# A change to a kernel

A Trainium2 kernel in raw Bass. Each change is traced through the code before it is run; then its result is given, and at the end why.

## The inputs

From the reference program:

~~~python
kernel_name = 'mk_decoder_postln_d1_seqx_r4_9b294b'
~~~

The reference program's inputs, by name, type and shape:

~~~text
x: float32 [4, 512, 256]
ctx_1024: float32 [4, 512, 256]
mask_Bx1x1xS2_ff0: float32 [4, 1, 1, 512]
L0_attn_Wq: float32 [256, 256]
L0_attn_bq: float32 [256]
L0_attn_Wk: float32 [256, 256]
L0_attn_bk: float32 [256]
L0_attn_Wv: float32 [256, 256]
L0_attn_bv: float32 [256]
L0_attn_Wg: float32 [256, 1]
L0_attn_bg: float32 [1]
L0_xattn_Wq: float32 [256, 256]
L0_xattn_bq: float32 [256]
L0_xattn_Wk: float32 [256, 256]
L0_xattn_bk: float32 [256]
L0_xattn_Wv: float32 [256, 256]
L0_xattn_bv: float32 [256]
L0_xattn_Wo: float32 [256, 256]
L0_xattn_bo: float32 [256]
L0_ffn_clip_x: float32 [1]
L0_ffn_clip_down: float32 [1]
L0_ffn_w_gate: float32 [704, 256]
L0_ffn_w_up: float32 [704, 256]
L0_ffn_w_down: float32 [256, 704]
~~~

## The kernel

This version passes the check below. Parts that the changes do not touch are left out, as marked.

~~~python
import math
from contextlib import ExitStack
import numpy as np
import concourse.bass as bass
from concourse import mybir
F32 = mybir.dt.float32
BF16 = mybir.dt.bfloat16
F16 = mybir.dt.float16
I32 = mybir.dt.int32
ALU = mybir.AluOpType
ACT = mybir.ActivationFunctionType
AX = mybir.AxisListType
P = 128
B, S, H = 4, 512, 256
NH, DH = 16, 16
I = 704
HC = H // P
CH = NH // HC
NT = S // P
GH = 4
NG = NH // GH
TG = GH * NT
VC = 32
IT = -(-I // P)
ISZ = [min(P, I - P * i) for i in range(IT)]
PARTS = 3
SPLIT_Q = (0, 1, 2, 0, 1, 0)
SPLIT_K = (0, 0, 0, 1, 1, 2)
SK = len(SPLIT_Q) * DH
SM = SK + PARTS * GH
RING = 4
MUL_KT = (0, 2)
DVE_LAG, ACT_LAG, POOL_LAG = 2, 1, 1
NP = 8
QMAX = 127.0
MAGIC = 12582912.0
LN_SHIFT = 43
EPS = 1e-5
LOW = -3.0e38
SCALE = 1.0 / math.sqrt(DH)
FT = B * S // P
TC = B * S // 512
STACK_DMAS = 2 * PARTS
class Step:
    def __init__(self, p1, shift, p2, norm, fetch, stacks):
        self.p1, self.shift, self.p2, self.norm, self.fetch, self.stacks = p1, shift, p2, norm, fetch, stacks
        self.items = [[] for _ in range(TG)]
def expand(task):
    what, rest = task[0], task[1:]
    if what in ("q", "k"):
        jobs = [(what, *rest, c) for c in range(HC)]
        return [j for job in jobs for j in (job, ("middle", *job), ("low", *job))]
    if what == "v":
        return [(what, *rest, i) for i in range(NT // 2)]
    if what == "gate":
        return [("gate", *rest, 0), ("gates", *rest), ("diagonals", *rest), ("gate", *rest, 1), ("reach", *rest)]
    if what == "pens":
        return [("pen", rest[0], t, k) for t in rest[1] for k in range(PEN_OPS)]
    if what == "lpB":
        return [("lpB", *rest, kt) for kt in range(NT)]
    if what == "residual":
        return [("x1sum", *rest, t) for t in range(NT)] + [("x1stats", *rest, t) for t in range(NT)]
    if what == "ln1":
        return [("x1", *rest, t) for t in range(NT)] + [("x1T", *rest, c) for c in range(HC)]
    if what == "wo":
        return [("c2T", *rest, c) for c in range(HC)] \
            + [("wo", *rest, i) for i in range(NT // 2)] \
            + [("x2stats", *rest, t) for t in range(NT)]
    if what == "ln2":
        return [("x2", *rest, t) for t in range(NT)] + [("x2max", *rest)]
    if what == "wprep":
        jobs = [("wscale", *rest)]
        if rest[0] < 2:
            return jobs + [("wround", *rest, it) for it in range(IT)] + [("wturn", *rest, c) for c in range(HC)]
        return jobs + [("wround", *rest, c) for c in range(HC)] + [("wturn", *rest, i) for i in range(3)]
    return [task]
QUIET_SLOTS = (0, 1, 4, 5, 8, 9, 12, 13)
LONG_SLOTS = (1, 5, 9, 13)
def long_job(job):
    return job[0] in ("q", "k", "v", "wo") or job[0] == "gate" and job[2] == 0
def make_plan():
    groups = [("s", 0, g) for g in range(NG)]
    for b in range(1, B):
        groups += [("s", b, g) for g in range(NG)] + [("c", b - 1, g) for g in range(NG)]
    groups += [("c", B - 1, g) for g in range(NG)]
    steps = []
    def add(group=None, tasks=(), at=(), fetch=(), stacks=None):
        p1 = None if group is None else groups.index(group)
        last = steps[-1] if steps else None
        if stacks is None:
            stacks = [p1 + 1] if p1 is not None and p1 + 1 < len(groups) else []
        s = Step(p1, last and last.p1, last and last.shift, last and last.p2, list(fetch), list(stacks))
        if s.shift is not None:
            at = [(0, ("shift", s.shift, 0)), (0, ("shift", s.shift, 1)), (1, ("shift", s.shift, 2)),
                  (1, ("shift", s.shift, 3)), (7, ("m", s.shift)), (8, ("load_m", s.shift))] + list(at)
        if s.norm is not None:
            at = [(2, ("last_context", s.norm, 0)), (3, ("last_context", s.norm, 1)), (4, ("oT", s.norm)),
                  (6, ("norm", s.norm))] + list(at)
        for slot, job in at:
            s.items[slot].append(job)
        for lo, hi, task in tasks:
            jobs, after = expand(task), lo
            for k, job in enumerate(jobs):
                slot = max(after, min(hi, lo + k * (hi - lo + 1) // len(jobs)))
                if job[0] in BANK_JOBS:
                    near = [i for i in (LONG_SLOTS if long_job(job) else QUIET_SLOTS)
                            if slot <= i <= slot + 3 and not any(j[0] in BANK_JOBS for j in s.items[i])]
                    slot = near[0] if near else slot
                    after = min(slot + 1, TG - 1)
                s.items[slot].append(job)
# ... lines 111 to 115 left out
    add(("s", 0, 0), stacks=[2, 3], fetch=[("xT", 1), ("cT", 0), ("xres", 0), ("mask", 0), ("xres", 1), ("masks", 1)],
        tasks=[(1, 4, ("v", "s", 0)), (6, 15, ("lpB", 0))])
    add(("s", 0, 1), stacks=[], at=[(15, ("mask_col",))], tasks=[(0, 5, ("gate", 1)), (4, 15, ("q", "s", 1)), (7, 15, ("pens", 1, (0,)))])
    add(("s", 0, 2), stacks=[], tasks=[(1, 11, ("k", "s", 1)), (0, 15, ("pens", 1, (1, 2)))])
    add(("s", 0, 3), at=[(14, ("ln", 1))], tasks=[(0, 13, ("pens", 1, (3,)))])
    add(("s", 1, 0), tasks=[(1, 11, ("k", "c", 0)), (8, 14, ("v", "c", 0))])
    add(("s", 1, 1), at=[(4, ("lpB", 1, 0)), (8, ("lpB", 1, 1)), (12, ("lpB", 1, 2)), (13, ("v", "s", 1, 0))])
    add(("s", 1, 2), at=[(0, ("lpB", 1, 3)), (4, ("v", "s", 1, 1))], fetch=[("xT", 2)], tasks=[(6, 9, ("residual", 0)), (12, 15, ("ln1", 0))])
    add(("s", 1, 3), tasks=[(1, 6, ("q", "c", 0)), (7, 8, ("mask", 0)), (8, 14, ("gate", 2))])
    add(("c", 0, 0), fetch=[("cT", 1)], tasks=[(0, 15, ("pens", 2, (0, 1)))])
    add(("c", 0, 1), tasks=[(2, 13, ("q", "s", 2)), (0, 15, ("pens", 2, (2, 3)))])
    add(("c", 0, 2), tasks=[(0, 10, ("k", "s", 2)), (8, 15, ("residual", 1))])
    add(("c", 0, 3), at=[(0, ("ln", 2))], tasks=[(5, 14, ("v", "s", 2)), (15, 15, ("mask", 1)), (0, 0, ("x1bias", 0)), (2, 13, ("ln1", 1))])
    for b in range(2, B):
        more = b < B - 1
# ... lines 131 to 153 left out
PEN_OPS = 7
PROLOGUE = expand(("gate", 0)) \
# ... lines 156 to 160 left out
BANK_JOBS = ("q", "k", "v", "gate", "lpB", "x1T", "c2T", "wo", "wturn", "m", "norm")
def every_job(steps):
    return PROLOGUE + [job for s in steps for slot in s.items for job in slot]
def decoder_layer(nc, a, out):
# ... lines 165 to 169 left out
    def last_self(b):
        return groups.index(("s", b, NG - 1))
    def last_cross(b):
        return groups.index(("c", b, NG - 1))
    with ExitStack() as whole:
        def sem(name):
            return whole.enter_context(nc.semaphore(name))
        ps = whole.enter_context(nc.psum_tensor("ps", [P, 8, 512], F32))
        MAX_BANKS, EXP_BANKS, PV_BANK, SIDE_BANKS = (0, 1), (2, 3, 4), 5, (6, 7)
        parts_d = {(x, w): nc.dram_tensor(f"parts_{x}{w}", (B, HC, PARTS, DH, CH, S), BF16, kind="Internal").ap()
                   for x in "qk" for w in "sc"}
        def sb(name, shape, dt, ctx=whole):
            return ctx.enter_context(nc.sbuf_tensor(name, shape, dt))
# ... lines 183 to 205 left out
        W = {n: sb("w_" + n, [P, HC, H], F32, att) for n in ("qs", "ks", "vs", "qc", "kc", "vc", "o")}
# ... lines 207 to 215 left out
        QS = sb("QS", [P, RING, GH, S], BF16, att)
        KS = sb("KS", [P, RING, GH, S], BF16, att)
# ... lines 218 to 233 left out
        V = {w: sb("v_" + w, [P, NT, NH, VC], F32, att) for w in "sc"}
        probs = sb("probs", [P, NP, S], F32, att)
        unused = sb("unused", [P, 2, S], BF16, att)
        mx = sb("mx", [P, 2, NT, GH], F32, att)
        mrest = sb("mrest", [P, NT, GH], F32, att)
        mparts = sb("mparts", [P, NT, PARTS, GH], BF16, att)
        own_rows = sb("own_rows", [VC, GH], BF16, att)
        mT = sb("mT", [PARTS * GH, S], BF16, att)
        oT = sb("oT", [P, S], F32, att)
        rsum = sb("rsum", [P, NT, GH], F32, att)
        ctxt = {w: sb("ctx_" + w, [P, NT, H], F32, att) for w in "sc"}
# ... lines 245 to 248 left out
        w_int = sb("w_int", [P, IT, H], BF16, att)
        w_diag = dist[:, 0:H].bitcast(F32).rearrange("p (c n) -> p c n", c=HC)
        w_raws = [t[:, :, :].rearrange("p a b -> p (a b)") for t in (pen, lp)] \
            + [V["s"][:, :, :, :].rearrange("p a b c -> p (a b c)")]
        w_raw = [r[:, 0:IT * H].rearrange("p (a b) -> p a b", a=IT) for r in w_raws[0:2]]
        att.close()
        ffn = ExitStack()
        h_all = sb("h_all", [P, IT, B * S], F32, ffn)
        h_int = sb("h_int", [P, IT, B * S], BF16, ffn)
        xq = sb("xq", [P, FT, H], BF16, ffn)
        xqT = sb("xqT", [P, HC, B * S], BF16, ffn)
        x_round = sb("x_round", [P, FT, H], F32, ffn)
        silu = sb("silu", [P, 2, 512], F32, ffn)
        y = sb("y", [P, 2, NT, H], F32, ffn)
        f_scale = sb("f_scale", [P, 2 * IT], F32, ffn)
        out_row = sb("out_row", [P, H], F32, ffn)
        ffn.close()
        loaded = {n: sem("loaded_" + n) for n in ("gate", "qk", "v", "rest", "xT", "cT", "xres0", "xres1", "mask0", "mask1")}
        w_loaded = [sem(f"ffn_weight_loaded{n}") for n in range(3)]
        consts = sem("consts_made")
        biases = sem("biases_scaled")
        side_full = [sem("side_bank_full0"), sem("side_bank_full1")]
        side_free = [sem("side_bank_free0"), sem("side_bank_free1")]
        parts_made = [sem("parts_made0"), sem("parts_made1")]
        parts_stored = [sem("parts_stored0"), sem("parts_stored1")]
# ... lines 274 to 282 left out
        own_rows_made = sem("own_rows_made")
        shift_made = sem("shift_parts_made")
        shift_loaded = sem("shift_in_stack")
        exp_scores = sem("scores_for_exp")
# ... lines 287 to 305 left out
        w_quantised = sem("weight_quantised")
        f_top = sem("ffn_maxima")
        f_exp = sem("clip_exp")
        table_ready = sem("silu_table_loaded")
        f_bank = sem("ffn_maxima_moved")
        xq_made = sem("x_integers")
        xq_turned = sem("x_integers_in_psum")
        xqT_made = sem("x_integers_transposed")
        scales_made = sem("ffn_scales_made")
        gu_full = sem("gate_up_products")
        silu_made = sem("silu_made")
        h_made = sem("hidden_made")
        h_rounded = sem("hidden_rounded")
        h_clipped = sem("hidden_integers_clipped")
        h_ints = sem("hidden_integers")
        down_full = sem("down_products")
        y_scaled = sem("out_rows_scaled")
        y_summed = sem("out_rows_summed")
        shift_y_made = sem("out_row_shifts_made")
        y_made = sem("out_rows_made")
        out_stored = [sem("out_stored0"), sem("out_stored1")]
        def bank(u):
            return ps[:, SIDE_BANKS[u % 2], :]
        def bank_bf(u):
            return bank(u).bitcast(BF16)
        def before(eng, u):
            if u >= 2:
                eng.wait_ge(side_free[u % 2], u // 2)
        def full(eng, u):
            eng.wait_ge(side_full[u % 2], u // 2 + 1)
        def used(eng, *units):
            for bank_no in (0, 1):
                mine = [u // 2 + 1 for u in units if u % 2 == bank_no]
                if mine:
                    eng.wait_ge(side_free[bank_no], max(mine))
        def strip(t):
            return neg_abs[:, (NT - 1 - t) * P:(NT - 1 - t) * P + S]
        def norms_of(kind, b):
            return [unit[("norm", groups.index((kind, b, g)))] for g in range(NG)]
        log_kt = [kt for kt in range(NT) if kt not in MUL_KT]
        def logs(b, kt):
            return len(log_kt) * b + log_kt.index(kt) + 1
        def multiplied(n, kt):
            before_n = sum(k == "s" for k, _, _ in groups[:n])
            return GH * (len(MUL_KT) * before_n + MUL_KT.index(kt) + 1)
        slots = [(s, i) for s in steps for i in range(TG)]
        def slots_behind(lag):
            for k in range(len(slots) + lag):
                s, i = slots[k] if k < len(slots) else (None, None)
                before_s, before_i = slots[k - lag] if k >= lag else (None, None)
                yield s, i, before_s.items[before_i] if before_s else []
        def units_of(t):
            return [unit[job] for job in expand(t) if job in unit]
        def mask_row(b):
            return mask_rest[:, b - 1, :] if b else mask_row0[:, :]
        block = whole.enter_context(nc.Block())
        @block.sync
        def _(sp):
            def rows(w):
                return w.rearrange("(c p) n -> p c n", p=P)
            for what, pairs in (("gate", [(xT[:, :, :], rows(a["xT"][0])), (wg[:, :], a["Wg"]), (bg[:, :], a["bg"])]),
                                ("qk", [(W["qs"][:, :, :], rows(a["Wqs"])), (bias_qk[:, :, :], a["bqk"]),
                                        (W["ks"][:, :, :], rows(a["Wks"]))]),
                                ("v", [(W["vs"][:, :, :], rows(a["Wvs"])), (bias_v["s"][:, :], a["bvs"])])):
                for dst, src in pairs:
                    sp.dma_start(dst, src).then_inc(loaded[what], 16)
            def store_parts(jobs):
                for job in jobs:
                    if job[0] == "low":
                        what, kind, b, c = job[1:]
                        w = qk_at[job[1:]]
                        sp.wait_ge(parts_made[w % 2], w // 2 + 1)
                        sp.dma_start(parts_d[(what, kind)][b, c].rearrange("a d h n -> (d h) a n"),
                                     parts[:, w % 2, :, :]).then_inc(parts_stored[w % 2], 16)
# ... lines 380 to 406 left out
            def load_weight(n):
                src = a[("w_gate", "w_up", "w_down")[n]]
                if n == 2:
                    for c in range(HC):
                        sp.dma_start(w_raws[2][:, c * I:(c + 1) * I], src[c * P:(c + 1) * P, :])\
                            .then_inc(w_loaded[n], 16)
                else:
                    sp.dma_start(w_raw[n][:, 0:IT - 1, :], rows(src[0:P * (IT - 1), :])).then_inc(w_loaded[n], 16)
                    sp.dma_start(w_raw[n][0:ISZ[-1], IT - 1, :], src[P * (IT - 1):I, :]).then_inc(w_loaded[n], 16)
            def fetch(what, b):
                if what == "xT":
# ... lines 418 to 456 left out
            for tc in range(TC):
                sp.wait_ge(y_made, tc + 1)
                sp.dma_start(out[tc * 512:(tc + 1) * 512, :].rearrange("(t p) n -> p t n", p=P),
                             y[:, tc % 2, :, :]).then_inc(out_stored[tc % 2], 16)
            sp.wait_ge(out_stored[0], 16 * (TC // 2))
            sp.wait_ge(out_stored[1], 16 * (TC // 2))
        @block.gpsimd
        def _(pool):
            g = nc.gpsimd
            made = 0
            def const(ins):
                nonlocal made
                made += 1
                ins.then_inc(consts, 1)
                pool.wait_ge(consts, made)
            const(g.memset(ones_f[:, :], 1.0))
            const(g.memset(minus_half[:, :], -0.5))
# ... lines 474 to 488 left out
            def inverse_deviation():
                nonlocal norms
                norms += 1
                pool.wait_ge(var_made, norms)
                link(g.tensor_scalar(rstd[:, :], mv[:, :, 1], EPS, None, ALU.add))
                g.tensor_tensor(rstd[:, :], rstd[:, :], minus_half[:, :], ALU.pow).then_inc(rstd_made, 1)
            def link(ins):
                nonlocal chain
                chain += 1
                ins.then_inc(pool_step, 1)
                pool.wait_ge(pool_step, chain)
            def multiply(n, i):
                T = TG * n + i
                kt = i // GH
                if groups[n][2] == 0 and i % GH == 0:
                    used(pool, unit[("lpB", groups[n][1], kt)])
                pool.wait_ge(exp_done, T + 1)
                g.tensor_tensor(probs[:, T % NP, :], probs[:, T % NP, :], penT[:, MUL_KT.index(kt), :], ALU.mult)\
                    .then_inc(pen_applied, 1)
            def do(job):
                if job[0] in ("q", "k"):
                    w = qk_at[job]
                    used(pool, unit[job])
                    if w:
                        pool.wait_ge(parts_made[(w - 1) % 2], (w - 1) // 2 + 1)
                    g.tensor_tensor(rest[:, :], proj[:, w % 2, :], parts[:, w % 2, 0, :], ALU.subtract)\
                        .then_inc(rest_made, 1)
                elif job[0] == "low":
                    w = qk_at[job[1:]]
                    pool.wait_ge(middle_made, w + 1)
                    g.tensor_tensor(parts[:, w % 2, 2, :], rest[:, :], parts[:, w % 2, 1, :], ALU.subtract)\
                        .then_inc(parts_made[w % 2], 1)
                elif job[0] in ("x1stats", "x2stats") and job[2] == NT - 1:
                    inverse_deviation()
                elif job[0] == "x1bias":
                    used(pool, *[unit[("x1T", job[1], c)] for c in range(HC)])
                    pool.wait_ge(loaded["rest"], 16 * 8)
                    rows = x1[:, job[1] % 2, :, :]
                    g.tensor_tensor(rows, rows, bias_o[:, :].unsqueeze(1).broadcast_to((P, NT, H)), ALU.add)\
                        .then_inc(x1_biased, 1)
            for job in PROLOGUE:
                do(job)
            for s, i, items in slots_behind(POOL_LAG):
                if s is not None and s.p2 is not None and groups[s.p2][0] == "s" and i // GH in MUL_KT:
                    multiply(s.p2, i)
                for job in items:
                    do(job)
            for tc in range(TC):
                if tc < TC - 1:
                    pool.wait_ge(y_scaled, tc + 1)
                    rows = y[:, tc % 2, :, :]
                    g.tensor_tensor(rows, rows, x2[:, NT * tc:NT * tc + NT, :], ALU.add).then_inc(y_summed, 1)
                inverse_deviation()
                pool.wait_ge(rstd_made, norms)
                if tc:
                    pool.wait_ge(y_made, tc)
                g.tensor_tensor(shift_y[:, :], mv[:, :, 0], rstd[:, :], ALU.mult).then_inc(pool_step, 1)
                chain += 1
                pool.wait_ge(pool_step, chain)
                g.tensor_tensor(shift_y[:, :], shift_y[:, :], minus_one[:, :], ALU.mult).then_inc(shift_y_made, 1)
        @block.scalar
        def _(act):
            s_ = nc.scalar
            def copy_out(dst, src, u):
                return s_.activation(dst, src, ACT.Copy).then_inc(side_free[u % 2], 1)
            def do(job):
                what, u = job[0], unit.get(job)
                if u is not None and what not in ("v", "wo", "norm") and job != ("wturn", 2, 2):
                    full(act, u)
                if what in ("q", "k"):
# ... lines 559 to 565 left out
                    for dst in (proj[:, w % 2, :], parts[:, w % 2, 0, :]):
                        ins = s_.activation(dst, bank(u), ACT.Identity, bias=bias_qk[:, col, c:c + 1],
                                            scale=SCALE if what == "q" else 1.0)
                    ins.then_inc(side_free[u % 2], 1)
                elif what == "middle":
                    w = qk_at[job[1:]]
                    act.wait_ge(rest_made, w + 1)
                    s_.activation(parts[:, w % 2, 1, :], rest[:, :], ACT.Copy).then_inc(middle_made, 1)
                elif what == "gate":
                    b, i = job[1:]
# ... lines 576 to 582 left out
                elif what == "reach":
                    if job[1]:
                        act.wait_ge(pen_made, job[1])
                    act.wait_ge(gates_made, job[1] + 1)
                    s_.activation(reach[:, :], w_col[:, :], ACT.Exp, scale=math.log(S - 2.0)).then_inc(reach_exp, 1)
                elif what == "ln":
                    b = job[1]
                    act.wait_ge(pen_made, b + 1)
                    if b:
                        act.wait_ge(max_done, TG * (last_self(b - 1) + 1))
                        used(act, *units_of(("lpB", b - 1))[2:])
                    s_.activation(lp[:, :, :], pen[:, :, :], ACT.Ln, scale=2.0 ** LN_SHIFT).then_inc(lp_made, 1)
                elif what == "lpB":
                    b, kt = job[1:]
# ... lines 597 to 604 left out
                    else:
                        s_.activation(lpT_hi[:, log_kt.index(kt), :], bank(u), ACT.Copy).then_inc(lp_hi_made, 1)
                elif what == "x1T":
                    copy_out(x1T[:, job[2], :], bank(u), u)
# ... lines 609 to 620 left out
                elif what == "oT":
                    n = job[1]
                    act.wait_ge(pv_done, NT * (n + 1))
                    if n:
                        full(act, unit[("norm", n - 1)])
                    s_.activation(oT[:, :], ps[:, PV_BANK, :], ACT.Copy).then_inc(o_copied, 1)
                elif what == "wturn":
                    n, i = job[1:]
# ... lines 629 to 635 left out
            def exponential(n, i):
                kind, b, g = groups[n]
                T = TG * n + i
                act.wait_ge(exp_scores, T + 1)
                if i % GH == 0 and T >= NP:
                    act.wait_ge(pv_done, (T - NP) // GH + 1)
                if kind == "c" and i == 0:
                    act.wait_ge(mask_col_made, 1)
                bias = mask_col[:, b, i // GH:i // GH + 1] if kind == "c" else 0.0
                s_.activation(probs[:, T % NP, :], ps[:, EXP_BANKS[T % 3], :], ACT.Exp, bias=bias)\
                    .then_inc(exp_done, 1)
            act.wait_ge(gate_ready, 1)
            for job in PROLOGUE:
                do(job)
            act.wait_ge(loaded["rest"], 16 * 8)
            for s, i, items in slots_behind(ACT_LAG):
                if s is not None and s.p2 is not None:
                    exponential(s.p2, i)
                for job in items:
                    do(job)
            s_.activation(sig[:, :], clips[:, :], ACT.Exp, scale=-1.0).then_inc(f_exp, 1)
            act.wait_ge(f_exp, 1)
            s_.activation(table_call[:, :], clips[:, :], ACT.Silu).then_inc(table_ready, 1)
            for c in range(TC):
                act.wait_ge(xq_turned, c + 1)
                s_.activation(xqT[:, :, c * 512:(c + 1) * 512],
                              ps[:, 4 + c, :].bitcast(BF16).rearrange("p (c n) -> p c n", c=HC), ACT.Copy)\
                    .then_inc(xqT_made, 1)
            act.wait_ge(scales_made, 1)
            for n in range(IT * TC):
                it, m = n // TC, ISZ[n // TC]
                act.wait_ge(gu_full, n + 1)
                if n >= 2:
                    act.wait_ge(h_made, n - 1)
                s_.activation(silu[0:m, n % 2, :], ps[0:m, 2 * (n % 4), :], ACT.Silu, scale=f_scale[0:m, it:it + 1])\
                    .then_inc(silu_made, 1)
            def integers(tc):
                cols = slice(tc * 512, (tc + 1) * 512)
                for i, (lo, hi) in enumerate(H_GROUPS):
                    m = ISZ[lo]
                    act.wait_ge(h_rounded, len(H_GROUPS) * (tc - 1) + i + 1)
                    s_.activation(h_int[0:m, lo:hi, cols], h_all[0:m, lo:hi, cols], ACT.Copy, bias=-MAGIC)\
                        .then_inc(h_ints, 1)
            integers(1)
            for tc in range(TC):
                if tc + 2 < TC:
                    integers(tc + 2)
                act.wait_ge(shift_y_made, tc + 1)
                act.wait_ge(rstd_made, B * 2 + tc + 1)
                for t in range(NT):
                    ins = s_.activation(y[:, tc % 2, t, :], y[:, tc % 2, t, :], ACT.Identity,
                                        bias=shift_y[:, t:t + 1], scale=rstd[:, t:t + 1])
                ins.then_inc(y_made, 1)
        @block.vector
        def _(dve):
            v = nc.vector
            chain = 0
            norms = [0]
            def link(ins):
                nonlocal chain
                chain += 1
                ins.then_inc(dve_step, 1)
                dve.wait_ge(dve_step, chain)
            def shift_parts(n):
                m = mx[:, n % 2, :, :]
                return [lambda: v.tensor_scalar(mparts[:, :, 0, :], m, -1.0, None, ALU.mult),
                        lambda: v.scalar_tensor_tensor(mrest[:, :, :], m, -1.0, mparts[:, :, 0, :],
                                                       ALU.mult, ALU.subtract),
                        lambda: v.tensor_copy(mparts[:, :, 1, :], mrest[:, :, :]),
                        lambda: v.tensor_tensor(mparts[:, :, 2, :], mrest[:, :, :], mparts[:, :, 1, :],
                                                ALU.subtract)]
            def row_max(n, i):
                kind, b, g = groups[n]
                j, t = i // NT, i % NT
                if kind == "s" and g == 0 and i == 0:
                    dve.wait_ge(lp_made, b + 1)
                dve.wait_ge(max_scores, TG * n + i + 1)
                v.tensor_tensor_reduce(out=unused[:, i % 2, :], in0=ps[:, MAX_BANKS[i % 2], :],
                                       in1=lp[:, t, :] if kind == "s" else mask_row(b),
                                       scale=1.0, scalar=LOW, op0=ALU.add, op1=ALU.max,
                                       accum_out=mx[:, n % 2, t, j:j + 1]).then_inc(max_done, 1)
            def normalise(n):
                kind, b, g = groups[n]
                u = unit[("norm", n)]
                full(dve, u)
                if n:
                    used(dve, unit[("norm", n - 1)])
                o = bank(u).rearrange("p (t j d) -> p t j d", t=NT, j=GH)
                link(v.reciprocal(rsum[:, :, :], o[:, :, :, DH]))
                v.tensor_tensor(
                    ctxt[kind][:, :, GH * DH * g:GH * DH * (g + 1)].rearrange("p t (j d) -> p t j d", j=GH),
                    o[:, :, :, 0:DH], rsum[:, :, :].unsqueeze(3).broadcast_to((P, NT, GH, DH)), ALU.mult)\
                    .then_inc(side_free[u % 2], 1)
            def statistics(src, t):
                ins = v.bn_stats(stats[:, t, :], src[:, t, :])
                if t == NT - 1:
                    link(ins)
                    for i in range(NT):
                        ins = v.bn_aggr(mv[:, i, :], stats[:, i, :])
                    ins.then_inc(var_made, 1)
            def normal(dst, src, t, done):
                if t == 0:
                    norms[0] += 1
                    dve.wait_ge(rstd_made, norms[0])
                ins = v.tensor_scalar(dst, src, mv[:, t, 0:1], rstd[:, t:t + 1], ALU.subtract, ALU.mult)
                if t == NT - 1:
                    ins.then_inc(done, 1)
            def round_to(dst, src, inverse):
                link(v.tensor_scalar(dst, src, inverse, -QMAX - 1.0, ALU.mult, ALU.max))
                return v.tensor_scalar(dst, dst, QMAX, MAGIC, ALU.min, ALU.add)
# ... lines 746 to 807 left out
            def do(job):
# ... lines 809 to 830 left out
                elif what == "mask_col":
                    dve.wait_ge(loaded["rest"], 16 * 8)
                    v.tensor_scalar(mask_col[:, :, :], mask_col[:, :, :], -1000000000.0, None, ALU.mult)\
                        .then_inc(mask_col_made, 1)
                elif what == "pen":
                    penalty(*job[1:])
                elif what == "shift":
                    n, k = job[1:]
                    if k == 0:
                        dve.wait_ge(max_done, TG * (n + 1))
                        if n:
                            full(dve, unit[("m", n - 1)])
                    ins = shift_parts(n)[k]()
                    if k < 3:
                        link(ins)
                    else:
                        ins.then_inc(shift_made, 1)
                elif what == "norm":
                    normalise(job[1])
                elif what == "v":
                    w, b, i = job[1:]
                    full(dve, u)
                    if b == 0:
                        dve.wait_ge(consts, N_CONSTS)
                        dve.wait_ge(loaded["v" if w == "s" else "rest"], 16 * (2 if w == "s" else 8))
                    if b:
                        last = (last_self if w == "s" else last_cross)(b - 1)
                        dve.wait_ge(pv_done, NT * last + 2 * i + 2)
                    v.tensor_tensor(V[w][:, 2 * i:2 * i + 2, :, 0:DH],
# ... lines 860 to 862 left out
                elif what == "lpB":
# ... lines 864 to 869 left out
                    k = log_kt.index(kt)
                    v.tensor_tensor(lpT_lo[:, k, :], bank(u), lpT_hi[:, k, :], ALU.subtract)\
                        .then_inc(side_free[u % 2], 1)
                elif what == "x1sum":
# ... lines 874 to 930 left out
            def whole_max(cols, which, dst):
                link(v.tensor_reduce(scal[:, 0:1], amax[:, cols], AX.X, ALU.max))
                v.tensor_copy(scal[:, 1:2], scal[:, 0:1]).then_inc(f_top, 1)
                dve.wait_ge(f_bank, 2 * which + 1)
                link(v.tensor_reduce(scal[0:1, 2:3], ps[0:1, 6, 0:P], AX.X, ALU.max))
                link(v.tensor_scalar(scal[0:1, 3:4], scal[0:1, 2:3], sig[0:1, which:which + 1], 1.0 / QMAX,
                                     ALU.mult, ALU.mult))
                v.tensor_copy(scal[0:1, 4:5], scal[0:1, 3:4]).then_inc(f_top, 1)
                dve.wait_ge(f_bank, 2 * which + 2)
                link(v.tensor_copy(scal[:, dst:dst + 1], ps[:, 7, 0:1]))
                link(v.reciprocal(scal[:, dst + 1:dst + 2], scal[:, dst:dst + 1]))
            dve.wait_ge(f_exp, 1)
# ... lines 943 to 946 left out
            def quantise_x(c):
                rows = slice(c * NT, (c + 1) * NT)
                link(round_to(x_round[:, rows, :], x2[:, rows, :], scal[:, 6:7]))
                v.tensor_scalar(xq[:, rows, :], x_round[:, rows, :], -MAGIC, None, ALU.add).then_inc(xq_made, 1)
            quantise_x(0)
            link(v.tensor_scalar(f_scale[:, 0:IT - 1], w_scale[:, 0:IT - 1], scal[:, 5:6], None, ALU.mult))
            m = ISZ[-1]
            link(v.tensor_scalar(f_scale[:, IT:2 * IT - 1], w_scale[:, IT:2 * IT - 1], scal[:, 5:6], None, ALU.mult))
            link(v.tensor_scalar(f_scale[0:m, IT - 1:IT], w_scale[0:m, IT - 1:IT], scal[0:m, 5:6], None, ALU.mult))
            v.tensor_scalar(f_scale[0:m, 2 * IT - 1:2 * IT], w_scale[0:m, 2 * IT - 1:2 * IT], scal[0:m, 5:6],
                            None, ALU.mult).then_inc(scales_made, 1)
            for c in range(1, TC):
                quantise_x(c)
            dve.wait_ge(scales_made, 1)
            for n in range(IT * TC):
                it, tc, m = n // TC, n % TC, ISZ[n // TC]
                dve.wait_ge(silu_made, n + 1)
                v.scalar_tensor_tensor(h_all[0:m, it, tc * 512:(tc + 1) * 512], ps[0:m, 2 * (n % 4) + 1, :],
                                       f_scale[0:m, IT + it:IT + it + 1], silu[0:m, n % 2, :],
                                       ALU.mult, ALU.mult).then_inc(h_made, 1)
                if tc == TC - 1 and it:
                    v.tensor_reduce(amax[:, IT + it - 1:IT + it], h_all[:, it - 1, :], AX.X, ALU.max,
                                    apply_absolute_value=True)
            dve.wait_ge(h_made, IT * TC)
            link(v.tensor_reduce(amax[0:m, 2 * IT - 1:2 * IT], h_all[0:m, IT - 1, :], AX.X, ALU.max,
                                 apply_absolute_value=True))
            whole_max(slice(IT, 2 * IT), 1, 7)
            link(v.tensor_scalar(out_row[:, :], down_row[:, :], scal[:, 7:8], None, ALU.mult))
            def round_h(tc):
                for lo, hi in H_GROUPS:
                    rows, cols = ISZ[lo], slice(tc * 512, (tc + 1) * 512)
                    h, ints = h_all[0:rows, lo:hi, cols], h_int[0:rows, lo:hi, cols]
                    ins = v.tensor_scalar(h, h, scal[0:rows, 8:9], MAGIC, ALU.mult, ALU.add)
                    if tc:
                        ins.then_inc(h_rounded, 1)
                    else:
                        link(ins)
                        link(v.tensor_scalar(ints, h, -MAGIC, -QMAX - 1.0, ALU.add, ALU.max))
                        v.tensor_scalar(ints, ints, QMAX, None, ALU.min).then_inc(h_clipped, 1)
            def clip_h(tc):
                for i, (lo, hi) in enumerate(H_GROUPS):
                    ints = h_int[0:ISZ[lo], lo:hi, tc * 512:(tc + 1) * 512]
                    dve.wait_ge(h_ints, len(H_GROUPS) * (tc - 1) + i + 1)
                    v.tensor_scalar(ints, ints, -QMAX - 1.0, QMAX, ALU.max, ALU.min).then_inc(h_clipped, 1)
            round_h(0)
            round_h(1)
            clip_h(1)
            for tc in range(TC):
                dve.wait_ge(down_full, tc + 1)
                if tc >= 2:
                    dve.wait_ge(out_stored[tc % 2], 16 * (tc // 2))
                rows = y[:, tc % 2, :, :]
                ins = v.tensor_tensor(rows, ps[:, 2 * tc:2 * tc + 2, :].rearrange("p a (b n) -> p (a b) n", b=2),
                                      out_row[:, :].unsqueeze(1).broadcast_to((P, NT, H)), ALU.mult)
                if tc < TC - 1:
                    ins.then_inc(y_scaled, 1)
                else:
                    link(ins)
                    link(v.tensor_tensor(rows, rows, x2[:, NT * tc:NT * tc + NT, :], ALU.add))
                if tc + 2 < TC:
                    round_h(tc + 2)
                    clip_h(tc + 2)
                if tc < TC - 1:
                    dve.wait_ge(y_summed, tc + 1)
                if tc:
                    dve.wait_ge(y_made, tc)
                for t in range(NT):
                    statistics(rows, t)
        @block.tensor
        def _(pe):
            mm, tr = nc.tensor.matmul, nc.tensor.transpose
            def do(job):
                half = job[0] == "half"
                if half:
                    job = job[1:]
                what, u = job[0], unit.get(job)
                halves = (0,) if half else (1,) if ("half", *job) in every_set else (0, 1)
                if u is not None and 0 in halves:
                    before(pe, u)
                if what in ("q", "k"):
# ... lines 1027 to 1030 left out
                    elif src is cT:
                        pe.wait_ge(loaded["cT"], 16 * (b + 1))
                        pe.wait_ge(loaded["rest"], 16 * 8)
                    elif not b:
                        pe.wait_ge(loaded["qk"], 16 * 3)
                    else:
# ... lines 1037 to 1078 left out
                elif what == "m":
                    pe.wait_ge(shift_made, job[1] + 1)
                    for t in range(NT):
                        ins = tr(bank_bf(u)[0:PARTS * GH, t * P:(t + 1) * P],
# ... lines 1083 to 1109 left out
            def turn(u, tiles):
                for i, x in enumerate(tiles):
                    ins = tr(bank(u)[:, i * P:(i + 1) * P], x, ident_f[:, :])
                ins.then_inc(side_full[u % 2], 1)
            def products(u, i, src, w, halves):
                for tt in halves:
                    for k in range(HC):
                        ins = mm(bank(u)[:, tt * H:(tt + 1) * H], src[:, k, (2 * i + tt) * P:(2 * i + tt + 1) * P],
                                 w[:, k, :], start=k == 0, stop=k == HC - 1)
                if 1 in halves:
                    ins.then_inc(side_full[u % 2], 1)
            def max_tile(n, i):
                j, t, slot = i // NT, i % NT, n % RING
                if i == 0:
                    pe.wait_ge(stack_loaded[slot], 16 * STACK_DMAS * (n // RING + 1))
                if TG * n + i >= 2:
                    pe.wait_ge(max_done, TG * n + i - 1)
                mm(ps[:, MAX_BANKS[i % 2], :], QS[0:SK, slot, j, t * P:(t + 1) * P], KS[0:SK, slot, j, :],
                   start=True, stop=True).then_inc(max_scores, 1)
# ... lines 1129 to 1148 left out
            def context(n, kt, half):
# ... lines 1150 to 1155 left out
                T = TG * n + GH * kt
# ... lines 1157 to 1173 left out
            for s in steps:
                for i in range(TG):
                    if s.p1 is not None and TG * s.p1 + i + 2 < TG * len(groups):
                        max_tile(s.p1 + (i + 2) // TG, (i + 2) % TG)
                    if s.p2 is not None:
                        exp_tile(s.p2, i)
                        if i % GH >= 2 and i > GH:
# ... lines 1181 to 1183 left out
            def move_max(which):
                pe.wait_ge(f_top, 2 * which + 1)
                tr(ps[0:1, 6, 0:P], scal[:, 1:2], ident_f[:, :]).then_inc(f_bank, 1)
                pe.wait_ge(f_top, 2 * which + 2)
                mm(ps[:, 7, 0:1], ones_f[0:1, :], scal[0:1, 4:5], start=True, stop=True).then_inc(f_bank, 1)
            move_max(0)
            def turn_x(n):
                pe.wait_ge(xq_made, n + 1)
                for c in range(HC):
                    for t in range(NT):
                        o = (c * NT + t) * P
                        ins = tr(ps[:, 4 + n, :].bitcast(BF16)[:, o:o + P], xq[:, n * NT + t, c * P:(c + 1) * P],
                                 ident_b[:, :])
                ins.then_inc(xq_turned, 1)
            turn_x(0)
            for n in range(IT * TC):
                it, tc, m = n // TC, n % TC, ISZ[n // TC]
                if n >= 4:
                    pe.wait_ge(h_made, n - 3)
                if it == 0:
                    if tc < TC - 1:
                        turn_x(tc + 1)
                    pe.wait_ge(xqT_made, tc + 1)
                for z, w in enumerate((gateT, upT)):
                    for k in range(HC):
                        ins = mm(ps[0:m, 2 * (n % 4) + z, :], w[:, k, it * P:it * P + m],
                                 xqT[:, k, tc * 512:(tc + 1) * 512], start=k == 0, stop=k == HC - 1)
                ins.then_inc(gu_full, 1)
            move_max(1)
            for tc in range(TC):
                pe.wait_ge(h_clipped, len(H_GROUPS) * (tc + 1))
                for q in range(NT):
                    o = ps[:, 2 * tc + q // 2, (q % 2) * H:(q % 2 + 1) * H]
                    for it in range(IT):
                        m = ISZ[it]
                        col = (NT * tc + q) * P
                        ins = mm(o, h_int[0:m, it, col:col + P], downT[0:m, it, :], start=it == 0, stop=it == IT - 1)
                ins.then_inc(down_full, 1)
H_GROUPS = ((0, 3), (3, IT - 1), (IT - 1, IT))
N_CONSTS = 12 + PARTS
def kernel(**inputs):
# ... lines 1225 to 1230 left out
    def by_dim(w):
        return w.reshape(*w.shape[:-1], HC, CH, DH).swapaxes(-1, -2).reshape(w.shape)
    def on_rows(w):
        return np.broadcast_to(w, (P, w.shape[-1]))
    def by_partition(w):
        return w.reshape(-1, P).T
# ... lines 1237 to 1252 left out
    for name, v in arrays.items():
        v = np.ascontiguousarray(v)
        sent[f"in_{name}"] = v
        args[name] = nc.dram_tensor(f"in_{name}", v.shape, mybir.dt.from_np(v.dtype), kind="ExternalInput").ap()
    out = nc.dram_tensor("out", (B * S, H), F32, kind="ExternalOutput").ap()
# ... lines 1258 to 1261 left out
~~~

## The check

Each version is built for the chip and then run in the instruction-level simulator with its race detector on. The run must end, and the outputs must be finite and agree with the reference within bounds. A version can fail by a data race, a semaphore race, a deadlock, NaN or inf, wrong values, a read of memory that it has not written, or a refusal by the build. The simulator fills memory that was never written with NaN and refuses most reads of bytes that still belong to an earlier tile. The race detector takes semaphore waits and drains, with what follows from them, as order. Queue order serves between TensorE's matmuls and transposes, except in the row-tile case below; on another engine it does not order a compute instruction's write after an earlier compute instruction's read, whatever the distance. It also counts as data races, when nothing orders them, two engines on one PSUM bank and 32-partition quadrant, reads included; two matmuls from different row tiles of one tiling mode into one bank and quadrant; and two Pool instructions in which different Q7 cores both read or both write the same 16 partitions, the cores being counted from each operand's start partition. A wait on an engine's compute instruction covers its earlier compute instructions. Most reads of SBUF or PSUM bytes last written under another tensor's name are refused, padding included.

## Change 1, to the kernel above

~~~diff
--- before.py
+++ after.py
@@ -28,9 +28,10 @@
 SPLIT_K = (0, 0, 0, 1, 1, 2)
 SK = len(SPLIT_Q) * DH
 SM = SK + PARTS * GH
+SILUS = 4
 RING = 4
 MUL_KT = (0, 2)
-DVE_LAG, ACT_LAG, POOL_LAG = 2, 1, 1
+DVE_LAG, ACT_LAG, POOL_LAG = 2, 0, 1
 NP = 8
 QMAX = 127.0
 MAGIC = 12582912.0
@@ -92,10 +93,10 @@
         s = Step(p1, last and last.p1, last and last.shift, last and last.p2, list(fetch), list(stacks))
         if s.shift is not None:
             at = [(0, ("shift", s.shift, 0)), (0, ("shift", s.shift, 1)), (1, ("shift", s.shift, 2)),
-                  (1, ("shift", s.shift, 3)), (7, ("m", s.shift)), (8, ("load_m", s.shift))] + list(at)
+                  (1, ("shift", s.shift, 3)), (5, ("m", s.shift)), (6, ("load_m", s.shift))] + list(at)
         if s.norm is not None:
-            at = [(2, ("last_context", s.norm, 0)), (3, ("last_context", s.norm, 1)), (4, ("oT", s.norm)),
-                  (6, ("norm", s.norm))] + list(at)
+            at = [(1, ("last_context", s.norm, 0)), (2, ("last_context", s.norm, 1)), (2, ("oT", s.norm)),
+                  (4, ("norm", s.norm))] + list(at)
         for slot, job in at:
             s.items[slot].append(job)
         for lo, hi, task in tasks:
@@ -258,7 +259,8 @@
         xq = sb("xq", [P, FT, H], BF16, ffn)
         xqT = sb("xqT", [P, HC, B * S], BF16, ffn)
         x_round = sb("x_round", [P, FT, H], F32, ffn)
-        silu = sb("silu", [P, 2, 512], F32, ffn)
+        silu = sb("silu", [P, SILUS, 512], F32, ffn)
+        ups = sb("ups", [P, 2, 512], F32, ffn)
         y = sb("y", [P, 2, NT, H], F32, ffn)
         f_scale = sb("f_scale", [P, 2 * IT], F32, ffn)
         out_row = sb("out_row", [P, H], F32, ffn)
@@ -315,6 +317,8 @@
         gu_full = sem("gate_up_products")
         silu_made = sem("silu_made")
         h_made = sem("hidden_made")
+        up_made = sem("up_scaled")
+        h_pool_made = sem("hidden_made_by_gpsimd")
         h_rounded = sem("hidden_rounded")
         h_clipped = sem("hidden_integers_clipped")
         h_ints = sem("hidden_integers")
@@ -358,6 +362,15 @@
             return [unit[job] for job in expand(t) if job in unit]
         def mask_row(b):
             return mask_rest[:, b - 1, :] if b else mask_row0[:, :]
+        def by_pool(n):
+            return n % 3 == 2
+        def pools(n):
+            return sum(by_pool(i) for i in range(n))
+        def hidden(eng, n):
+            if by_pool(n):
+                eng.wait_ge(h_pool_made, pools(n + 1))
+            else:
+                eng.wait_ge(h_made, n + 1 - pools(n + 1))
         block = whole.enter_context(nc.Block())
         @block.sync
         def _(sp):
@@ -533,6 +546,12 @@
                     multiply(s.p2, i)
                 for job in items:
                     do(job)
+            for n in range(IT * TC):
+                if by_pool(n):
+                    it, tc, m, k = n // TC, n % TC, ISZ[n // TC], pools(n)
+                    pool.wait_ge(up_made, k + 1)
+                    g.tensor_tensor(h_all[0:m, it, tc * 512:(tc + 1) * 512], ups[0:m, k % 2, :],
+                                    silu[0:m, n % SILUS, :], ALU.mult).then_inc(h_pool_made, 1)
             for tc in range(TC):
                 if tc < TC - 1:
                     pool.wait_ge(y_scaled, tc + 1)
@@ -665,10 +684,16 @@
             for n in range(IT * TC):
                 it, m = n // TC, ISZ[n // TC]
                 act.wait_ge(gu_full, n + 1)
-                if n >= 2:
-                    act.wait_ge(h_made, n - 1)
-                s_.activation(silu[0:m, n % 2, :], ps[0:m, 2 * (n % 4), :], ACT.Silu, scale=f_scale[0:m, it:it + 1])\
+                if n >= SILUS:
+                    hidden(act, n - SILUS)
+                s_.activation(silu[0:m, n % SILUS, :], ps[0:m, 2 * (n % 4), :], ACT.Silu, scale=f_scale[0:m, it:it + 1])\
                     .then_inc(silu_made, 1)
+                if by_pool(n):
+                    k = pools(n)
+                    if k >= 2:
+                        act.wait_ge(h_pool_made, k - 1)
+                    s_.activation(ups[0:m, k % 2, :], ps[0:m, 2 * (n % 4) + 1, :], ACT.Copy,
+                                  scale=f_scale[0:m, IT + it:IT + it + 1]).then_inc(up_made, 1)
             def integers(tc):
                 cols = slice(tc * 512, (tc + 1) * 512)
                 for i, (lo, hi) in enumerate(H_GROUPS):
@@ -676,10 +701,9 @@
                     act.wait_ge(h_rounded, len(H_GROUPS) * (tc - 1) + i + 1)
                     s_.activation(h_int[0:m, lo:hi, cols], h_all[0:m, lo:hi, cols], ACT.Copy, bias=-MAGIC)\
                         .then_inc(h_ints, 1)
-            integers(1)
+            for tc in range(1, TC):
+                integers(tc)
             for tc in range(TC):
-                if tc + 2 < TC:
-                    integers(tc + 2)
                 act.wait_ge(shift_y_made, tc + 1)
                 act.wait_ge(rstd_made, B * 2 + tc + 1)
                 for t in range(NT):
@@ -696,14 +720,17 @@
                 chain += 1
                 ins.then_inc(dve_step, 1)
                 dve.wait_ge(dve_step, chain)
-            def shift_parts(n):
+            def shift_part(n, k):
                 m = mx[:, n % 2, :, :]
-                return [lambda: v.tensor_scalar(mparts[:, :, 0, :], m, -1.0, None, ALU.mult),
-                        lambda: v.scalar_tensor_tensor(mrest[:, :, :], m, -1.0, mparts[:, :, 0, :],
-                                                       ALU.mult, ALU.subtract),
-                        lambda: v.tensor_copy(mparts[:, :, 1, :], mrest[:, :, :]),
-                        lambda: v.tensor_tensor(mparts[:, :, 2, :], mrest[:, :, :], mparts[:, :, 1, :],
-                                                ALU.subtract)]
+                if k == 0:
+                    link(v.tensor_scalar(mparts[:, :, 0, :], m, -1.0, None, ALU.mult))
+                elif k == 1:
+                    link(v.scalar_tensor_tensor(mrest[:, :, :], m, -1.0, mparts[:, :, 0, :], ALU.mult, ALU.subtract))
+                elif k == 2:
+                    link(v.tensor_copy(mparts[:, :, 1, :], mrest[:, :, :]))
+                else:
+                    v.tensor_tensor(mparts[:, :, 2, :], mrest[:, :, :], mparts[:, :, 1, :], ALU.subtract)\
+                        .then_inc(shift_made, 1)
             def row_max(n, i):
                 kind, b, g = groups[n]
                 j, t = i // NT, i % NT
@@ -840,11 +867,7 @@
                         dve.wait_ge(max_done, TG * (n + 1))
                         if n:
                             full(dve, unit[("m", n - 1)])
-                    ins = shift_parts(n)[k]()
-                    if k < 3:
-                        link(ins)
-                    else:
-                        ins.then_inc(shift_made, 1)
+                    shift_part(n, k)
                 elif what == "norm":
                     normalise(job[1])
                 elif what == "v":
@@ -960,14 +983,18 @@
             dve.wait_ge(scales_made, 1)
             for n in range(IT * TC):
                 it, tc, m = n // TC, n % TC, ISZ[n // TC]
-                dve.wait_ge(silu_made, n + 1)
-                v.scalar_tensor_tensor(h_all[0:m, it, tc * 512:(tc + 1) * 512], ps[0:m, 2 * (n % 4) + 1, :],
-                                       f_scale[0:m, IT + it:IT + it + 1], silu[0:m, n % 2, :],
-                                       ALU.mult, ALU.mult).then_inc(h_made, 1)
+                if not by_pool(n):
+                    dve.wait_ge(silu_made, n + 1)
+                    v.scalar_tensor_tensor(h_all[0:m, it, tc * 512:(tc + 1) * 512], ps[0:m, 2 * (n % 4) + 1, :],
+                                           f_scale[0:m, IT + it:IT + it + 1], silu[0:m, n % SILUS, :],
+                                           ALU.mult, ALU.mult).then_inc(h_made, 1)
                 if tc == TC - 1 and it:
+                    for i in range(TC):
+                        hidden(dve, TC * (it - 1) + i)
                     v.tensor_reduce(amax[:, IT + it - 1:IT + it], h_all[:, it - 1, :], AX.X, ALU.max,
                                     apply_absolute_value=True)
-            dve.wait_ge(h_made, IT * TC)
+            for i in range(TC):
+                hidden(dve, TC * (IT - 1) + i)
             link(v.tensor_reduce(amax[0:m, 2 * IT - 1:2 * IT], h_all[0:m, IT - 1, :], AX.X, ALU.max,
                                  apply_absolute_value=True))
             whole_max(slice(IT, 2 * IT), 1, 7)
@@ -991,6 +1018,7 @@
             round_h(0)
             round_h(1)
             clip_h(1)
+            round_h(2)
             for tc in range(TC):
                 dve.wait_ge(down_full, tc + 1)
                 if tc >= 2:
@@ -1004,8 +1032,9 @@
                     link(ins)
                     link(v.tensor_tensor(rows, rows, x2[:, NT * tc:NT * tc + NT, :], ALU.add))
                 if tc + 2 < TC:
-                    round_h(tc + 2)
                     clip_h(tc + 2)
+                if tc + 3 < TC:
+                    round_h(tc + 3)
                 if tc < TC - 1:
                     dve.wait_ge(y_summed, tc + 1)
                 if tc:
@@ -1199,7 +1228,10 @@
             for n in range(IT * TC):
                 it, tc, m = n // TC, n % TC, ISZ[n // TC]
                 if n >= 4:
-                    pe.wait_ge(h_made, n - 3)
+                    if by_pool(n - 4):
+                        pe.wait_ge(up_made, pools(n - 3))
+                    else:
+                        hidden(pe, n - 4)
                 if it == 0:
                     if tc < TC - 1:
                         turn_x(tc + 1)
~~~

### Trace

**Step 1. The diff in order.**
- `SILUS = 4` is a new constant. `ACT_LAG` goes from 1 to 0, so ScalarE runs a slot's jobs right after that slot's exponential.
- Plan slots: `m` 7→5, `load_m` 8→6, `last_context` 2,3→1,2, `oT` 4→2, `norm` 6→4.
- `silu` goes from 2 to 4 slots, `ups` [P,2,512] F32 is new, semaphores `up_made` and `h_pool_made` are new, and so are helpers `by_pool`, `pools`, `hidden`.
- GpSimd gets a product loop into `h_all` for n%3==2. ScalarE gets a scaled copy of the up bank into `ups`.
- ScalarE runs `integers(1..3)` before the output loop.
- `shift_parts` becomes `shift_part`.
- VectorE skips the Pool's n and waits with `hidden` before each reduce. `round_h` runs one chunk earlier.
- TensorE waits on `up_made` or `hidden` before reusing a bank pair.

**Step 2. ScalarE lag 0 against the Pool: can they block each other?** ScalarE `middle` at slot m waits `rest_made`, which the Pool gives for a `q`/`k` job of slot j in iteration j+1, after `multiply(s.p2, j+1)`. That multiply waits `exp_done` of slot j+1. If m equals j, ScalarE never reaches exponential j+1, and both stop. So m must be at least j+1. `expand` lists `middle` right after its job, and `after = min(slot + 1, TG - 1)` follows every bank job; only slot 15 would allow equality. Printed steps:
- ("s",0,1) `q`, 4..15: slot 5 is now held by `m`, so the first job stays at 4, with `middle` 6. The second asks for 10 and gets 13, with `middle` 14.
- `k` 1..11: 1, `middle` 2; second asks 6, gets 9, `middle` 10.
- ("s",1,3) `q` 1..6: 1, `middle` 2; second asks 4, 5 is taken, stays 4, `middle` 5.
- ("c",0,1) `q` 2..13: 2, `middle` 4; second 9, `middle` 10.
- ("c",0,2) `k` 0..10: 1, `middle` 2; second asks 5, stays 5 behind `m`, `middle` 7.

None reaches 15. The steps for b≥2 are left out.

**Step 3. Lag 0 against VectorE.** A VectorE job of slot j runs in iteration j+2. Its `row_max` there needs a tile that TensorE issues at slot j (`(i + 2) % TG`) ahead of the slot's items, so a same-slot ScalarE wait does not cut the chain. A tight printed case is `("ln", 1)` at slot 14 of ("s",0,3). For b=1 it waits `max_done` 16·(3+1)=64, the row maximum i=15 of that very step. TensorE issues that tile at slot 13, and VectorE needs nothing of ScalarE beyond slot 13. It also needs the last `pen`, of slot 12, which is VectorE iteration 14. The chain is free.

**Step 4. `lpB` overwriting tables that are in use.** In ("s",1,1) p1=5, shift=4, p2=3. `lpB` 0 is at slot 4, while group 3 uses kt 0 in slots 0..3. The Pool's multiplies of 0..3 run in iterations 0..3, and ScalarE has issued those exponentials. kt 1 at slot 8, kt 2 at 12 and kt 3 at the next slot 0 follow the same pattern. The write waits themselves are partly left out, but the schedule can satisfy them.

**Step 5. The moved context chain.** For n, `last_context` runs at slots 1 and 2 with all of kt 3's exponentials issued in the previous step. `oT` waits `pv_done` 4(n+1) at slot 2, and its `full(act, unit[("norm", n - 1)])` covers the old reader of `oT`. `norm` at 4 needs `o_copied` from slot 2. The next group's first context is at i=6 (`i % GH >= 2 and i > GH`), after `oT`. Exponential i=4 needs `pv_done` 4n (n being its own group), met at slot 2. `v` (s,1,1) at slot 4 needs 4·3+4=16, met at slot 2 as well.

**Step 6. `m` at 5.** Shift part 3 is a slot-1 job, so VectorE iteration 3. It needs only TensorE slot 1, so TensorE can wait at slot 5. `shift_part` keeps the links for k=0..2 and `shift_made` on k=3. `load_m` still follows `m`. Lines of `load_stack` and of the half-job insertion are left out.

**Step 7. Side banks.** Slot 4 may now hold `norm` and one more job, slot 5 `m` and one more. Each unit takes `before(pe, u)`, which needs unit u-2 freed; units are used in plan order. ScalarE and VectorE free them in order through their own waits. A half started one slot early would pass at most the one preceding unit in the printed steps.

**Step 8. Space and aliasing.** `silu` grows 4 KiB and `ups` adds 4 KiB. The ffn scope then holds 48+24+8+8+16+8+4+8+1 KiB plus 48 bytes, about 125 KiB. The total with `whole` cannot be formed. Tensors behind `silu` move by 8 KiB over old attention bytes. `f_scale` is written after `f_bank` and `f_exp`, behind TensorE's and ScalarE's attention work. `y` is written after `down_full`.

**Step 9. Product loop, first trips.** n=0,1 are VectorE, with banks 0/1 and 2/3. n=2 is the Pool's, k=0: ScalarE reads bank 4 into `silu` slot 2, then bank 5 into `ups` 0, and `up_made` is 1. The Pool waits for 1, which covers the earlier silu write too, and writes `h_all`. n=4: ScalarE waits `hidden(0)`, which is `h_made` ≥1. n=6: `hidden(2)` is `h_pool_made` ≥1. TensorE at n=6 waits `up_made` ≥ pools(3)=1, and both ScalarE reads of banks 4 and 5 are finished then.

**Step 10. Middle and last.** n=8 has k=2: `ups` 0 is reused after `h_pool_made` ≥1. n=23 has k=7, m=64, banks 6/7; the Pool's eighth increment follows. VectorE's `hidden(20..23)` asks `h_pool_made` 7, `h_made` 15 and 16, `h_pool_made` 8. The totals are 16 and 8. This wait also orders ScalarE's read of bank 7 before `move_max(1)` writes banks 6 and 7. At n=7, VectorE waits for products 0..3, which need nothing later. VectorE never reads the up bank of a Pool n, so within one n ScalarE and VectorE never read the same bank.

**Step 11. Operands.** The Pool reads `ups` and `silu` and writes `h_all`, all SBUF, as the PSUM page of the Trainium skill requires of GpSimd. The `Copy` has a [m,1] scale pointer. The Trainium skill's ScalarE page lets ACTIVATE take pointer scales and lists copy in every set; whether the builder accepts that pair is not shown by the printed calls, although `Silu` takes such a scale. The rounding order, up times scale then times silu, is kept.

**Step 12. Integer tail.** VectorE does rounds 0, 1, clip 1, round 2, so `h_rounded` is 6. In tc=0 it does clip 2 (`h_ints` 6), then round 3 (9). ScalarE's `integers(3)` waits for 9, which comes before VectorE's tc=1 wait on `y_made` 1. Clip 3 in tc=1 then finds `h_ints` 9. TensorE gets `h_clipped` 9 and 12. The Pool's `y_summed` 1 needs only `y_scaled`. No cycle closes.

**Step 13. Weighing.** The printed lines show no fault. The riskiest new access is the Pool's write of `h_all` with its reads of `ups` and `silu`, closed by `pool.wait_ge(up_made, k + 1)` and ScalarE's `hidden(act, n - SILUS)`. What remains is a deadlock from lag 0 in the unseen plan steps, and the `Copy` with a pointer scale. The forecast is a pass.

Verdict before the run: it passes the check (chance of passing: 79 in 100).

### Result

The version passed the check.

## Why change 1 passed

A near version deadlocked:

~~~text
DeadlockException: Deadlock detected!
simulate(): machine quiescent with 10 timeline(s) still parked — deadlock:
  Core 0: DVE waits for ACT, ACT waits for PE, PE waits for DVE.
  Core 0: DVE is stuck at I-3258 (EventSemaphore, just before kernel.py:713): log_penalties_made (Sem148) is 1 and must be >= 2. ACT I-1193 (Activation, kernel.py:594) would add 1, but comes 5 instructions after I-1187, where ACT is stuck; 2 more instructions would add to it.
[cut]
~~~

From that version to this one (the hunks that bear on the fault; 13 others are left out):

~~~diff
--- before.py
+++ after.py
@@ -29,7 +29,8 @@
 SK = len(SPLIT_Q) * DH
 SM = SK + PARTS * GH
+SILUS = 4
 RING = 4
 MUL_KT = (0, 2)
-DVE_LAG, ACT_LAG, POOL_LAG = 2, 2, 1
+DVE_LAG, ACT_LAG, POOL_LAG = 2, 0, 1
 NP = 8
 QMAX = 127.0
~~~

The most fragile point is the log of the next batch. `row_max(4, 0)` waits `lp_made` for b + 1 = 2, and only job `("ln", 1)`, at slot 14 of step ("s",0,3), supplies it.

With `ACT_LAG` 2, ScalarE reaches that job at slot 0 of step ("s",1,0), after `exponential(2, 0)`. That exponential needs the scores TensorE makes in the same slot. TensorE issues `max_tile(4, 2)` first, which waits `max_done` ≥ 16·4 + 2 − 1 = 65, the increment of the very row maximum that is blocked.

This matches the message: DVE waits for ACT, ACT for PE, PE for DVE, with `log_penalties_made` at 1 and needing 2. The log is I-1193, behind the stuck I-1187, likely that exponential. `exp_tile` is partly left out.

`DVE_LAG, ACT_LAG, POOL_LAG = 2, 0, 1` puts the log in iteration 14 of its own step, ahead of any slot that depends on group 4. The earlier passing kernel was protected by lag 1, which puts it in iteration 15. The rule comes from the code: each engine's stream is in order, so a producer must not stand behind a wait that needs its consumer.

The feed-forward product loop is kept right by `up_made`, `h_pool_made` and `hidden`.

On a chip. No chip run of this version is shown, and a pass in the simulator leaves that open.

The trace in hindsight. The forecast was right. Step 3 decided the lag question only in part: it followed what `("ln", 1)` waits for, and recounts right (`max_done` 64, tile 15 issued at slot 13), but left out `row_max(4, 0)`, which waits for its result. Step 2's slots recount, though its list omits the `k` job of ("s",1,0), which lands at 1 and 9 with middles at 2 and 10. Steps 9, 10 and 12 recount and close the new product loop and the integer tail.

Steps 4, 6 and 7 leaned on left-out lines; step 7's closing bound was a guess. The result settles, for this checker, step 11's doubt about `Copy` with a pointer scale and step 13's about lag 0 in the unseen steps.

To carry over. When a change alters how many slots one engine's jobs trail its main stream, check for each job both what it waits for and who waits for its result. The job must not fall behind an instruction of its own engine that needs that waiter to advance.
